# A change to a kernel

A Trainium2 kernel in raw Bass. Each change is traced through the code before it is run; then its result is given, and at the end why.

## The inputs

From the reference program:

~~~python
kernel_name = 'mk_sandwich_d2_jaxref_r8_34ea77'
~~~

The reference program's inputs, by name, type and shape:

~~~text
L0_attn_hidden_states: float32 [4, 512, 256]
L0_attn_Wq: float32 [256, 256]
L0_attn_Wk: float32 [256, 256]
L0_attn_Wv: float32 [256, 256]
L0_attn_Wb: float32 [256, 16]
L0_attn_o_norm_weight: float32 [16]
L0_attn_Wo: float32 [256, 256]
L0_ffn_w_router: float32 [64, 256]
L0_ffn_wg: float32 [64, 256, 176]
L0_ffn_wv: float32 [64, 256, 176]
L0_ffn_wo: float32 [64, 176, 256]
L0_ffn_swg: float32 [256, 176]
L0_ffn_swv: float32 [256, 176]
L0_ffn_swo: float32 [176, 256]
L1_attn_Wq: float32 [256, 256]
L1_attn_Wk: float32 [256, 256]
L1_attn_Wv: float32 [256, 256]
L1_attn_Wo: float32 [256, 256]
L1_ffn_w_gate: float32 [256, 1024]
L1_ffn_w_up: float32 [256, 1024]
L1_ffn_w_down: float32 [1024, 256]
~~~

## The kernel

This version passes the check below. Parts that the changes do not touch are left out, as marked.

~~~python
from contextlib import ExitStack
import concourse.bass as bass
import numpy as np
from concourse import mybir
F32 = mybir.dt.float32
BF16 = mybir.dt.bfloat16
I32 = mybir.dt.int32
U32 = mybir.dt.uint32
ALU = mybir.AluOpType
ACT = mybir.ActivationFunctionType
AX = mybir.AxisListType
ds = bass.ds
B, L, D = 4, 512, 256
T = B * L
P = 128
# ... lines 16 to 22 left out
C = 16
# ... lines 24 to 29 left out
XT = 160
NW = 8
ST = NT
MT = XT + ST
ZW = 1076
XW = D + 1 + 2 * TOPK
# ... lines 36 to 40 left out
for _name, _w in (("ident", P), ("pair", 2), ("eye16", DH), ("mask_a", C), ("mask_m", C), ("mean_blk", P),
                  ("heads", HP), ("causal", P), ("tri", P), ("ones", P), ("iota_e", NE), ("iota_p", 2),
                  ("k128", 16), ("cos", TB * DH // 2), ("sin", TB * DH // 2), ("shared", NT * (XW - D)), ("slots", MT),
# ... lines 44 to 47 left out
def constants():
# ... lines 49 to 74 left out
    put("slots", p[:, None] + P * np.arange(MT)[None])
    put("beyond", T + 1 + p[:, None])
    return c
class State:
    def __init__(self, nc, ctx):
# ... lines 80 to 85 left out
        self.rstd = ctx.enter_context(nc.sbuf_tensor("rstd", [P, NT], F32))
# ... lines 87 to 102 left out
def pipeline(eng, count, unroll, *stages):
    behind = max(lag for lag, _ in stages)
    first = -(-behind // unroll) * unroll
    passes = (count - first) // unroll
    def step(k, base):
        for lag, stage in stages:
            if 0 <= k - lag < count:
                stage(base + (k - lag), (k - lag) % unroll)
    for k in range(first):
        step(k, 0)
    with eng.Fori(0, passes) as c:
        for k in range(first, first + unroll):
            step(k, unroll * c)
    for k in range(first + unroll * passes, count + behind):
        step(k, 0)
# ... lines 118 to 143 left out
def finish_stats(nc, st, act, dve, eps_sem, root_sem, rstd_sem):
    if dve is not None:
        dve.tensor_scalar(st.rstd[:, :], st.mv[:, :, 1], EPS, None, ALU.add).then_inc(eps_sem, 1)
# ... lines 147 to 152 left out
def phase_update(nc, st, y, tag):
    with ExitStack() as ctx:
        sb, ps, sem = opener(nc, ctx, tag)
        eps, root, rstd = sem("eps"), sem("root"), sem("rstd")
        yn, xs, stat, agg = sem("yn"), sem("x"), sem("stat"), sem("agg")
# ... lines 158 to 164 left out
        def _(pool):
            for t in range(NT):
                pool.wait_ge(yn, t + 1)
                pool.tensor_tensor(st.x[:, t, :], st.x[:, t, :], y[:, t, :], ALU.add).then_inc(xs, 1)
        @block.vector
        def _(dve):
# ... lines 171 to 173 left out
            for t in range(NT + 2):
# ... lines 175 to 177 left out
                if t >= 2:
                    dve.wait_ge(xs, t - 1)
# ... lines 180 to 184 left out
def phase_delta_project(nc, st, w_in, qr, kvb, norms, wall, zeros):
    W = 3 * D + H
    VB = D + H
    with ExitStack() as ctx:
        sb, ps, sem = opener(nc, ctx, "dp")
        w_ld, eps, root, rstd = sem("w_ld"), sem("eps"), sem("root"), sem("rstd")
        xn_ok, xt_ps, xt_ok, proj = sem("xn"), sem("xt_ps"), sem("xt"), sem("proj")
# ... lines 192 to 206 left out
        def _(dve):
# ... lines 208 to 210 left out
            def normalise(n, k):
                dve.wait_ge(xt_ps, n + 1)
                dve.tensor_scalar(xn[:, k % 2, :], st.x[:, ds(n, 1), :], st.mv[:, ds(n, 1), 0],
                                  st.rstd[:, ds(n, 1)], ALU.subtract, ALU.mult).then_inc(xn_ok, 1)
            def finish(n, k):
                dve.wait_ge(sq_ok, n + 1)
                dve.tensor_reduce(norms[:, ds(n, 1), :], sq[:, k % 2, :].rearrange("p (h d) -> p h d", d=DH),
                                  AX.X, ALU.add).then_inc(ss_ok, 1)
                dve.wait_ge(tanh_ok, n + 3)
                dve.tensor_scalar(kvb[:, ds(n, 1), :, 2 * DH], th[:, k % 2, :], 0.5, 0.5,
                                  ALU.mult, ALU.add).then_inc(b_out, 1)
            pipeline(dve, NT, 2, (0, normalise), (2, finish))
        @block.tensor
        def _(pe):
            pe.sem_inc(xt_ps, 2)
            pe.wait_ge(w_ld, 16)
            def transposes(n, k):
# ... lines 228 to 231 left out
                last.then_inc(xt_ps, 1)
# ... lines 233 to 242 left out
            pipeline(pe, NT, 2, (0, transposes), (1, project))
        @block.scalar
        def _(act):
# ... lines 246 to 248 left out
            def take_xt(n, k):
                act.wait_ge(xt_ps, n + 3)
# ... lines 251 to 263 left out
            pipeline(act, NT, 2, (0, take_xt), (1, take))
# ... lines 265 to 356 left out
def phase_delta_scores(nc, st, kqt, kvb_dram, mkv, att):
    with ExitStack() as ctx:
        sb, ps, sem = opener(nc, ctx, "ds")
# ... lines 360 to 376 left out
        def _(act):
# ... lines 378 to 381 left out
            pipeline(act, NC_, 2, (0, copy_kq))
        @block.vector
        def _(dve):
# ... lines 385 to 393 left out
            pipeline(dve, NC_, 2, (0, expand_k), (1, take))
# ... lines 395 to 401 left out
        def _(pe):
# ... lines 403 to 413 left out
            pipeline(pe, NC_, 2, (0, scores))
def phase_delta_invert(nc, st, mkv, att, zeros, xs_dram, sum_dram, zero_sem):
    JB = 4
    NB = C // JB
    HC = 2 * HP
    with ExitStack() as ctx:
# ... lines 420 to 425 left out
        bank = [ps(f"bank{i}", [P, JB, P]) for i in range(2 * NB)]
        block = ctx.enter_context(nc.Block())
        @block.sync
        def _(sp):
            slots = xs_dram[0:XT * P, :].rearrange("(p r) d -> p (r d)", p=P)
# ... lines 431 to 439 left out
        def _(pe):
            for half in range(2):
                for jb in range(NB):
                    for j in range(JB):
                        last = pe.transpose(bank[half * NB + jb][:, j, :],
# ... lines 445 to 448 left out
            for half in range(2):
                pe.wait_ge(out_a, (half + 1) * NB // 2)
                pe.wait_ge(out_v, (half + 1) * NB // 2)
                for ib in range(NB):
                    for i in range(JB):
                        last = pe.transpose(bank[half * NB + ib][:, i, :],
                                            tt[:, ib * JB + i, half * HP:(half + 1) * HP, :], st.c("ident"))
                    last.then_inc(back, 1)
        def spread(eng, n, done):
            half, jb = n // NB, n % NB
# ... lines 459 to 464 left out
        def _(act):
            for n in range(0, 2 * NB, 2):
# ... lines 467 to 474 left out
        def _(dve):
            for n in range(1, 2 * NB, 2):
                spread(dve, n, out_v)
            dve.wait_ge(out_a, NB)
            dve.wait_ge(out_v, NB)
            dve.wait_ge(one, C)
            for i in range(1, C):
# ... lines 482 to 487 left out
                dve.tensor_reduce(tt[:, i, :, 0:i], terms, AX.X, ALU.add).then_inc(rows, 1)
            for n in range(2 * NB):
                half, ib = n // NB, n % NB
# ... lines 491 to 494 left out
def phase_delta_wy(nc, st, kqt, mkv, att, xt):
    with ExitStack() as ctx:
# ... lines 497 to 507 left out
        def _(pool):
# ... lines 509 to 511 left out
            pipeline(pool, NC_, 2, (0, expand_t))
        @block.scalar
        def _(act):
# ... lines 515 to 526 left out
            pipeline(act, NC_, 4, (0, copy_mk), (1, take_w))
        @block.vector
        def _(dve):
# ... lines 530 to 534 left out
            def take_x(n, u):
# ... lines 536 to 541 left out
            pipeline(dve, NC_, 4, (1, expand_w), (2, take_x))
        @block.tensor
        def _(pe):
# ... lines 545 to 563 left out
            pipeline(pe, NC_, 4, (0, w_part), (1, x_part))
# ... lines 565 to 641 left out
def phase_delta_out(nc, st, ot, wo_in, onw_in, y):
    with ExitStack() as ctx:
# ... lines 644 to 651 left out
        on = sb("on", [P, 2, HG, L])
# ... lines 653 to 666 left out
        def _(act):
# ... lines 668 to 678 left out
            def take_y(b, u):
# ... lines 680 to 682 left out
            pipeline(act, B, 2, (0, square), (0, take_root), (1, take_y))
        @block.vector
        def _(dve):
# ... lines 686 to 702 left out
            pipeline(dve, B, 2, (0, normalise), (1, take_stats))
# ... lines 704 to 707 left out
        def _(pe):
# ... lines 709 to 725 left out
            pipeline(pe, B, 2, (0, mean_squares), (1, project))
class Routing:
    def __init__(self, nc, ctx):
# ... lines 729 to 734 left out
        self.erow = sb("erow", [1, MT], I32)
        self.new = sb("new", [1, MT], I32)
        self.slot = sb("slot", [1, MT], I32)
def phase_route(nc, st, rt, wr_in, xna):
    with ExitStack() as ctx:
        sb, ps, sem = opener(nc, ctx, "ro")
        w_ld, eps, root, rstd = sem("w_ld"), sem("eps"), sem("root"), sem("rstd")
        xn_ok, xs_ok, xt_ps, xt_ok, l_ps, mx_ok, e_ok, rec, sc_ok, begun, top_ok, kept, idx_ok, idf_ok, hot_ok, sel_ok, cum_ok = (
            sem(n) for n in ("xn", "xs", "xt_ps", "xt", "l_ps", "mx", "e", "rec", "sc", "begun", "top", "kept", "idx", "idf", "hot",
# ... lines 744 to 765 left out
        def _(dve):
            dve.sem_inc(mx_ok, 2)
            dve.sem_inc(sc_ok, 2)
            dve.sem_inc(xt_ps, 2)
            finish_stats(nc, st, None, dve, eps, root, rstd)
            dve.memset(rt.cum[:, 0, :], 0.0).then_inc(cum_ok, 1)
            def normalise(n, u):
                dve.wait_ge(xt_ps, n + 1)
# ... lines 774 to 790 left out
            def index(n, u):
# ... lines 792 to 794 left out
                dve.max_index(idx[:, u, :], top[:, u, :], sc[:, u, :]).then_inc(idx_ok, 1)
            def to_float(n, u):
                dve.wait_ge(idx_ok, n + 1)
# ... lines 798 to 804 left out
            def any_choice(n, u):
                dve.wait_ge(hot_ok, n + 1)
                with nc.allow_low_precision("zeros and ones"):
                    dve.tensor_reduce(tile(n, rt.sel).rearrange("p o e -> p (o e)"),
                                      tile(n, rt.hot).rearrange("p o k e -> p e (o k)"), AX.X, ALU.add).then_inc(sel_ok, 1)
            def add_up(n, u):
                dve.wait_ge(sel_ok, n + 1)
                dve.wait_ge(cum_ok, n + 1)
                dve.tensor_tensor(tile(n + 1, rt.cum), tile(n, rt.cum), tile(n, rt.sel),
                                  ALU.add).then_inc(cum_ok, 1)
            pipeline(dve, NT, 2, (3, invert), (4, index), (0, normalise), (3, scale), (4, to_float), (2, row_max),
                     (3, largest), (4, one_hot), (5, any_choice), (6, add_up))
        @block.gpsimd
        def _(pool):
# ... lines 819 to 823 left out
            pipeline(pool, NT, 2, (0, copy))
        @block.tensor
        def _(pe):
            pe.wait_ge(w_ld, 16)
            def transposes(n, u):
# ... lines 829 to 832 left out
                last.then_inc(xt_ps, 1)
# ... lines 834 to 840 left out
            pipeline(pe, NT, 2, (0, transposes), (1, logits))
        @block.scalar
        def _(act):
# ... lines 844 to 846 left out
            def take_x(n, u):
                act.wait_ge(xt_ps, n + 3)
# ... lines 849 to 855 left out
            pipeline(act, NT, 2, (0, take_x), (2, exponentials))
def phase_dispatch(nc, st, rt, xna, xs_dram, zero_sem, n_zero):
    with ExitStack() as ctx:
# ... lines 859 to 870 left out
        erf = sb("erf", [1, MT])
        new = sb("new", [1, MT])
        run_ = sb("run", [1, MT])
        runi = sb("runi", [1, MT], I32)
        one = sb("one", [1, MT])
# ... lines 876 to 886 left out
        def _(sp):
            sp.dma_start(xs_dram[XT * P:MT * P, :].rearrange("(t p) d -> p t d", p=P), xna[:, :, :]).then_inc(sh_d, 16)
# ... lines 889 to 907 left out
        def _(dve):
# ... lines 909 to 912 left out
            dve.tensor_reduce(til[:, :], gt[:, :, :], AX.X, ALU.add).then_inc(til_ok, 1)
            dve.wait_ge(til_ok, 1)
            dve.tensor_tensor_scan(scan[:, :], st.c("ones")[:, 0:NE], til[:, :], 0.0, ALU.mult,
                                   ALU.add).then_inc(scan_ok, 1)
# ... lines 917 to 920 left out
            for i in range(2):
# ... lines 922 to 924 left out
                dve.tensor_reduce(ecol[:, i:i + 1], cmp_[:, i, :], AX.X, ALU.add).then_inc(ecol_ok, 1)
            dve.memset(erf[:, XT:MT], float(NE)).then_inc(erf_ok, 1)
# ... lines 927 to 931 left out
            dve.tensor_tensor(new[:, 1:MT], erf[:, 1:MT], erf[:, 0:MT - 1], ALU.not_equal).then_inc(new_ok, 1)
            dve.wait_ge(new_ok, 2)
            dve.tensor_copy(rt.new[:, :], new[:, :]).then_inc(er_ok, 1)
            dve.memset(one[:, :], 1.0).then_inc(new_ok, 1)
            dve.wait_ge(new_ok, 3)
            dve.tensor_tensor_scan(run_[:, :], one[:, :], new[:, :], 0.0, ALU.mult, ALU.add).then_inc(new_ok, 1)
            dve.wait_ge(new_ok, 4)
            dve.tensor_copy(runi[:, :], run_[:, :]).then_inc(new_ok, 1)
            dve.wait_ge(new_ok, 5)
            dve.tensor_scalar(rt.slot[:, :], runi[:, :], NW - 1, None, ALU.bitwise_and).then_inc(er_ok, 1)
            dve.wait_ge(base_ok, 2)
            with dve.Fori(0, NT // 2) as q:
                for u in range(2):
                    n = 2 * q + u
                    dve.wait_ge(r_ps, n + 1)
                    dve.tensor_tensor(posf[:, u, :], p_r[u][:, 0:NE], base[:, :], ALU.add).then_inc(posf_ok, 1)
                    dve.wait_ge(posf_ok, n + 3)
                    dve.tensor_tensor(prod[:, u], rt.hot[:, ds(n, 1)].rearrange("p o k e -> p (o k) e"),
                                      posf[:, u, :].unsqueeze(1).to_broadcast([P, TOPK, NE]),
                                      ALU.mult).then_inc(prod_ok, 1)
                    dve.wait_ge(prod_ok, n + 1)
                    dve.tensor_reduce(pos[:, u, 0:TOPK], prod[:, u], AX.X, ALU.add).then_inc(pos_ok, 1)
                    dve.wait_ge(pos_ok, n + 1)
                    dve.wait_ge(sent, n + 1)
                    dve.tensor_copy(posu[u][:, 0:TOPK], pos[:, u, 0:TOPK]).then_inc(posu_ok, 1)
                    dve.tensor_copy(stg[u][:, D + 1:D + 1 + TOPK], pos[:, u, 0:TOPK]).then_inc(posu_ok, 1)
        @block.scalar
        def _(act):
            with act.Fori(0, NT // 2) as q:
                for u in range(2):
                    n = 2 * q + u
                    act.wait_ge(sent, n + 1)
                    act.activation(stg[u][:, 0:D + 1], xna[:, ds(n, 1), 0:D + 1].rearrange("p o d -> p (o d)"),
                                   ACT.Copy).then_inc(stg_ok, 1)
                    act.activation(stg[u][:, D + 1 + TOPK:XW], rt.top[:, ds(n, 1), 0:TOPK].rearrange("p o k -> p (o k)"),
                                   ACT.Copy).then_inc(stg_ok, 1)
        @block.gpsimd
        def _(pool):
            pool.wait_ge(zero_sem, 16 * n_zero)
            with pool.Fori(0, NT // 2) as q:
                for u in range(2):
                    n = 2 * q + u
                    pool.wait_ge(posu_ok, 2 * n + 2)
                    pool.wait_ge(stg_ok, 2 * n + 2)
                    pool.sem_inc(begun, 1)
                    for k in range(TOPK):
                        pool.indirect_dma_start(xs_dram[0:XT * P, :],
                                                bass.IndirectOffsetOnAxis(posu[u][:, k:k + 1], 0),
                                                stg[u][:, :], None).then_inc(scat[u], 16)
                for u in range(2):
                    pool.wait_ge(scat[u], 16 * TOPK * (q + 1))
                    pool.sem_inc(sent, 1)
def phase_experts(nc, st, rt, xs_dram, sum_dram, zero_sem, n_zero, w_in):
    NB = 4
    YB = 8
    with ExitStack() as ctx:
        sb, ps, sem = opener(nc, ctx, "ex")
        ld_w = [sem(f"ld_w{i}") for i in range(NW)]
        ld_x = [sem(f"ld_x{i}") for i in range(NB)]
        added = [sem(f"added{i}") for i in range(2)]
        y_free, begun, mine_ok, part_ok, score_ok, none_ok, idx_ok = (
            sem(n) for n in ("y_free", "begun", "mine", "part", "score", "none", "idx"))
        xt_ps, xt_ok, gv_ps, sg_ok, h_ok, ht_ps, ht_ok, y_ps, y_ok, pad_ok = (
            sem(n) for n in ("xt_ps", "xt", "gv_ps", "sg", "h", "ht_ps", "ht", "y_ps", "y", "pad"))
        xs = sb("xs", [P, NB, XW])
        mine = sb("mine", [P, YB, TOPK])
        part = sb("part", [P, YB, TOPK])
        score = sb("score", [P, YB, 1])
        none = sb("none", [P, YB, 1])
        idx = [sb(f"idx{i}", [P, 1], U32) for i in range(YB)]
        w_ = sb("w", [P, NW, WX])
        xt = sb("xt", [P, 2, KD, P])
        sg = sb("sg", [P, 2, FE])
        h = sb("h", [P, 2, KF * P])
        ht = sb("ht", [P, 2, KF, P])
        y = [sb(f"y{i}", [P, D]) for i in range(YB)]
        p_x, p_gv, p_h, p_y = ([ps(f"p_{m}{i}", [P, 512]) for i in range(2)] for m in ("x", "gv", "h", "y"))
        block = ctx.enter_context(nc.Block())
        def slot(eng, n):
            return eng.value_load(rt.slot[0:1, ds(n, 1)], min_val=0, max_val=NW - 1)
        @block.gpsimd
# ... lines 1013 to 1022 stand in the diff
                    pool.sem_inc(y_free, 1)
                pool.wait_ge(y_ok, n + 3)
                pool.sem_inc(begun, 1)
# ... lines 1026 to 1032 stand in the diff
        def _(sp):
            sp.sem_inc(y_ps, NW)
            def load(n, k):
                e = sp.value_load(rt.erow[0:1, ds(n, 1)], min_val=0, max_val=NE)
                new = sp.value_load(rt.new[0:1, ds(n, 1)], min_val=0, max_val=1)
                w = slot(sp, n)
                sp.wait_ge(y_ps, n + 1)
                sp.dma_start(w_[:, ds(w, 1), :].rearrange("p o f -> p (o f)"),
                             w_in[ds(e, 1)].rearrange("o p f -> p (o f)"), cond=new).then_inc(ld_w[k], 16)
            pipeline(sp, MT, NW, (0, load))
        @block.tensor
        def _(pe):
            def h_part(n, k):
                pe.wait_ge(h_ok, n + 1)
                for c in range(KF):
                    last = pe.transpose(p_h[k % 2][:, c * P:(c + 1) * P], h[:, k % 2, c * P:(c + 1) * P], st.c("ident"))
                last.then_inc(ht_ps, 1)
            def x_part(n, k):
                pe.wait_ge(ld_x[k % NB], 4 * (n - k % NB) + 16)
                for c in range(KD):
                    last = pe.transpose(p_x[k % 2][:, c * P:(c + 1) * P], xs[:, k % NB, c * P:(c + 1) * P],
                                        st.c("ident"))
                last.then_inc(xt_ps, 1)
            def gv_part(n, k):
                w = slot(pe, n)
                pe.wait_ge(ld_w[k], 2 * (n - k) + 16)
                pe.wait_ge(xt_ok, n + 1)
                for c in range(KD):
                    last = pe.matmul(p_gv[k % 2][:, 0:2 * FE], xt[:, k % 2, c, :],
                                     w_[:, ds(w, 1), c * 2 * FE:(c + 1) * 2 * FE].rearrange("p o f -> p (o f)"),
                                     start=c == 0, stop=c == KD - 1)
                last.then_inc(gv_ps, 1)
            def y_part(n, k):
                w = slot(pe, n)
                pe.wait_ge(ht_ok, n + 1)
                pe.wait_ge(y_ok, n + 1)
                for c in range(KF):
                    own = slice(KD * 2 * FE + c * D, KD * 2 * FE + (c + 1) * D)
                    last = pe.matmul(p_y[k % 2][:, 0:D], ht[:, k % 2, c, :],
                                     w_[:, ds(w, 1), own].rearrange("p o f -> p (o f)"),
                                     start=c == 0, stop=c == KF - 1)
                last.then_inc(y_ps, 1)
# ... lines 1075 to 1080 stand in the diff
                               ACT.Copy).then_inc(xt_ok, 1)
            def gate(n, k):
                act.wait_ge(gv_ps, n + 1)
                act.activation(sg[:, k % 2, :], p_gv[k % 2][:, 0:FE], ACT.Silu).then_inc(sg_ok, 1)
            def take_h(n, k):
                act.wait_ge(ht_ps, n + 3)
# ... lines 1087 to 1093 stand in the diff
            dve.sem_inc(y_ok, 2)
            dve.sem_inc(y_free, YB)
            dve.sem_inc(idx_ok, NB)
            dve.wait_ge(pad_ok, 1)
            def gate(n, k):
                dve.wait_ge(sg_ok, n + 1)
                dve.wait_ge(ht_ps, n + 1)
                dve.tensor_tensor(h[:, k % 2, 0:FE], sg[:, k % 2, :], p_gv[k % 2][:, FE:2 * FE], ALU.mult).then_inc(h_ok, 1)
            def take_y(n, k):
                dve.wait_ge(y_ps, n + NW + 1)
                dve.wait_ge(y_free, n + 1)
                dve.tensor_scalar(y[k][:, :], p_y[k % 2][:, 0:D], score[:, k, :], None, ALU.mult).then_inc(y_ok, 1)
            def match(n, k):
                dve.wait_ge(ld_x[k % NB], 4 * (n - k % NB) + 16)
                dve.tensor_tensor(mine[:, k, :], xs[:, k % NB, D + 1:D + 1 + TOPK],
                                  st.c("slots")[:, ds(n, 1)].to_broadcast([P, TOPK]), ALU.is_equal).then_inc(mine_ok, 1)
                dve.tensor_scalar(none[:, k, :], xs[:, k % NB, D:D + 1], 0.0, st.c("beyond"),
                                  ALU.is_equal, ALU.mult).then_inc(none_ok, 1)
            def weigh(n, k):
                dve.wait_ge(mine_ok, n + 1)
                dve.tensor_tensor(part[:, k, :], mine[:, k, :], xs[:, k % NB, D + 1 + TOPK:XW], ALU.mult).then_inc(part_ok, 1)
            def find(n, k):
                dve.wait_ge(part_ok, n + 1)
                dve.wait_ge(none_ok, n + 1)
                dve.tensor_reduce(score[:, k, :], part[:, k, :], AX.X, ALU.add).then_inc(score_ok, 1)
# ... lines 1119 to 1125 stand in the diff
        y_ok, stat, agg = (sem(n) for n in ("y", "stat", "agg"))
        ld = [[sem(f"ld{i}_{b}") for b in range(B)] for i in range(2)]
        more = sb("more", [P, NT, D])
        stats = sb("stats", [P, NT, 6])
        block = ctx.enter_context(nc.Block())
        @block.sync
        def _(sp):
            for b in range(B):
                for i, dst in enumerate((yout, more)):
                    sp.dma_start(dst[:, b * TB:(b + 1) * TB, :],
                                 sum_dram[i][b * L:(b + 1) * L, :].rearrange("(t p) d -> p t d", p=P)
                                 ).then_inc(ld[i][b], 16)
            for i in range(2):
                for b in range(B):
                    sp.wait_ge(ld[i][b], 16)
        @block.vector
        def _(dve):
            for b in range(B):
                for i in range(2):
                    dve.wait_ge(ld[i][b], 16)
                own = slice(b * TB, (b + 1) * TB)
                dve.tensor_tensor(yout[:, own, :], yout[:, own, :], more[:, own, :], ALU.add).then_inc(y_ok, 1)
                dve.wait_ge(y_ok, b + 1)
                for n in range(b * TB, (b + 1) * TB):
                    dve.bn_stats(stats[:, n, :], yout[:, n, :]).then_inc(stat, 1)
            dve.wait_ge(stat, NT)
            for n in range(NT):
                dve.bn_aggr(st.mv[:, n, :], stats[:, n, :]).then_inc(agg, 1)
class AttentionData:
    def __init__(self, nc, ctx):
        def sb(name, shape):
            return ctx.enter_context(nc.sbuf_tensor(f"ad_{name}", shape, F32))
        self.qt = sb("qt", [P, HG, T])
        self.kt = sb("kt", [P, HG, T])
        self.v = sb("v", [P, NT, H, DH])
def phase_attention_project(nc, st, ad, w_in):
    with ExitStack() as ctx:
        sb, ps, sem = opener(nc, ctx, "ap")
        w_ld, eps, root, rstd = (sem(n) for n in ("w_ld", "eps", "root", "rstd"))
        xn_ok, xt_ps, xt_ok, qk_ps, rot_in, rot_ok, qkt_ps, v_out, qkt_out = (
            sem(n) for n in ("xn", "xt_ps", "xt", "qk_ps", "rot_in", "rot", "qkt_ps", "v_out", "qkt_out"))
        w = sb("w", [P, KD, 3 * D])
        xn = sb("xn", [P, 2, D])
        xt = sb("xt", [P, 2, KD, P])
        rc = sb("rc", [P, 2, 2 * D])
        rs = sb("rs", [P, 2, 2 * D])
        qk = sb("qk", [P, 2, 2 * D])
        p_x, p_qk, p_v, p_t = ([ps(f"p_{m}{i}", [P, 512]) for i in range(2)] for m in ("x", "qk", "v", "t"))
        block = ctx.enter_context(nc.Block())
        @block.sync
        def _(sp):
            sp.dma_start(w[:, :, :], w_in).then_inc(w_ld, 16)
            sp.wait_ge(w_ld, 16)
        @block.vector
        def _(dve):
            finish_stats(nc, st, None, dve, eps, root, rstd)
            def normalise(n, k):
                dve.wait_ge(xt_ps, n + 1)
                dve.tensor_scalar(xn[:, k % 2, :], st.x[:, ds(n, 1), :], st.mv[:, ds(n, 1), 0],
                                  st.rstd[:, ds(n, 1)], ALU.subtract, ALU.mult).then_inc(xn_ok, 1)
            def rotate(n, k):
                dve.wait_ge(qk_ps, n + 3)
                dve.wait_ge(rot_ok, 2 * n + 2)
                src = p_qk[k % 2][:, :].rearrange("p (h j s) -> p h j s", h=2 * H, s=2)
                for dst, name in ((rc, "cos"), (rs, "sin")):
                    table = st.c(name)[:, k * DH // 2:(k + 1) * DH // 2]
                    for s in range(2):
                        dve.tensor_tensor(dst[:, k % 2, :].rearrange("p (h j s) -> p h j s", h=2 * H, s=2)[..., s],
                                          src[..., s], table.unsqueeze(1).to_broadcast([P, 2 * H, DH // 2]),
                                          ALU.mult).then_inc(rot_in, 1)
            pipeline(dve, NT, TB, (0, normalise), (2, rotate))
        @block.gpsimd
        def _(pool):
            pool.sem_inc(rot_ok, 4)
            def combine(n, k):
                pool.wait_ge(rot_in, 4 * n + 12)
                pool.wait_ge(qkt_ps, n + 1)
                c, s, o = (a[:, k % 2, :].rearrange("p (m e) -> p m e", e=2) for a in (rc, rs, qk))
                pool.tensor_tensor(o[:, :, 0], c[:, :, 0], s[:, :, 1], ALU.subtract).then_inc(rot_ok, 1)
                pool.tensor_tensor(o[:, :, 1], s[:, :, 0], c[:, :, 1], ALU.add).then_inc(rot_ok, 1)
            pipeline(pool, NT, TB, (0, combine))
        @block.scalar
        def _(act):
# ... lines 1209 to 1212 left out
            def take_x(n, k):
                act.wait_ge(xt_ps, n + 3)
# ... lines 1215 to 1227 left out
            pipeline(act, NT, TB, (0, take_x), (1, take_v), (3, take_qk))
        @block.tensor
        def _(pe):
            pe.sem_inc(xt_ps, 2)
# ... lines 1232 to 1235 left out
            def x_part(n, k):
# ... lines 1237 to 1240 left out
                last.then_inc(xt_ps, 1)
# ... lines 1242 to 1257 left out
            pipeline(pe, NT, TB, (0, x_part), (1, qkv_part), (3, qkt_part))
# ... lines 1259 to 1282 left out
        on = sb("on", [P, HG, P])
# ... lines 1284 to 1455 left out
def phase_ffn(nc, st, wgu_in, wd_in, y):
    FQ = FF // 4
    with ExitStack() as ctx:
        sb, ps, sem = opener(nc, ctx, "ff")
        w_ld, wd_ld, eps, root, rstd, stat, agg = (sem(n) for n in ("w_ld", "wd_ld", "eps", "root", "rstd", "stat", "agg"))
        xn_ok, xt_ps, xt_ok, g_ps, u_ps, sg_ok, h_ok, abs_ok, c_ok, ef_ok, s_ok, k_ok, ht_ps, ht_ok, y_ps, y_ok = (
            sem(n) for n in ("xn", "xt_ps", "xt", "g_ps", "u_ps", "sg", "h", "abs", "c", "ef", "s", "k",
# ... lines 1463 to 1491 left out
        def _(dve):
            dve.sem_inc(xt_ps, 2)
# ... lines 1494 to 1498 left out
            def normalise(n, u):
                dve.wait_ge(xt_ps, n + 1)
                dve.tensor_scalar(xn[:, u, :], st.x[:, ds(n, 1), :], st.mv[:, ds(n, 1), 0], st.rstd[:, ds(n, 1)],
                                  ALU.subtract, ALU.mult).then_inc(xn_ok, 1)
            def gate(n, u):
# ... lines 1504 to 1527 left out
            pipeline(dve, NT, 2, (0, normalise), (3, compare), (2, gate), (3, select), (5, take_stats))
# ... lines 1529 to 1532 left out
        def _(pool):
            pool.sem_inc(k_ok, 5)
            def sums(n, u):
                c, e = cm[:, u], ef[:, u]
                pool.wait_ge(c_ok, 4 * n + 9)
                pool.tensor_tensor(e[:, 0], c[:, 1], c[:, 2], ALU.add).then_inc(ef_ok, 1)
                for s in range(2):
                    pool.tensor_tensor(e[:, 1, s], c[:, 1, s], c[:, 2, 1 - s], ALU.add).then_inc(ef_ok, 1)
                pool.wait_ge(ef_ok, 3 * n + 7)
                pool.wait_ge(k_ok, 4 * n + 1)
                pool.tensor_tensor(sm[:, u, 0], c[:, 0, 0], e[:, 0, 0], ALU.add).then_inc(s_ok, 1)
                pool.tensor_tensor(sm[:, u, 1], e[:, 0, 1], c[:, 0, 0], ALU.subtract).then_inc(s_ok, 1)
                pool.tensor_tensor(sm[:, u, 2], c[:, 0, 1], e[:, 1, 0], ALU.subtract).then_inc(s_ok, 1)
                pool.tensor_tensor(sm[:, u, 3], c[:, 0, 1], e[:, 1, 1], ALU.add).then_inc(s_ok, 1)
            pipeline(pool, NT, 2, (3, sums))
        @block.scalar
        def _(act):
# ... lines 1550 to 1557 left out
            def take_x(n, u):
                act.wait_ge(xt_ps, n + 3)
                act.wait_ge(u_ps, 2 * n + 1)
                act.activation(xt[:, u], p_t[:, 0:D].rearrange("p (c t) -> p c t", c=KD), ACT.Copy).then_inc(xt_ok, 1)
            def take_h(n, u):
# ... lines 1563 to 1567 left out
            def gate(n, u):
# ... lines 1569 to 1578 left out
            def take_y(n, u):
                act.wait_ge(y_ps, n + 3)
                act.activation(y[:, ds(n, 1), :].rearrange("p o d -> p (o d)"), p_y[:, 0:D], ACT.Copy).then_inc(y_ok, 1)
            pipeline(act, NT, 2, (1, take_x), (4, take_h), (2, gate), (2, magnitudes), (4, take_y))
        @block.tensor
        def _(pe):
            pe.wait_ge(w_ld, 16)
            pe.wait_ge(wd_ld, 16)
            def x_part(n, u):
# ... lines 1588 to 1591 left out
                last.then_inc(xt_ps, 1)
# ... lines 1593 to 1615 left out
            pipeline(pe, NT, 2, (1, x_part), (4, h_part), (2, gu_part), (4, y_part))
def phase_last(nc, st, y, out):
    with ExitStack() as ctx:
        sb, ps, sem = opener(nc, ctx, "la")
        eps, root, rstd, yn, xs, o_d, cp = (sem(n) for n in ("eps", "root", "rstd", "yn", "x", "out", "copied"))
# ... lines 1621 to 1625 left out
        def _(dve):
            finish_stats(nc, st, None, dve, eps, root, rstd)
            for t in range(NT):
# ... lines 1629 to 1631 left out
                dve.tensor_tensor(st.x[:, t, :], st.x[:, t, :], y[:, t, :], ALU.add).then_inc(xs, 1)
        @block.sync
        def _(sp):
            for b in range(B):
                sp.wait_ge(xs, TB * (b + 1))
# ... lines 1637 to 1639 left out
def build(nc, x, cst, w_dp, wo_d, onw, w_r, w_x, w_at, wo_a, w_gu, w_down, out):
    kvb_dram = nc.dram_tensor("kvb_dram", (T, H, KVW), F32, kind="Internal").ap()
    xs_dram = nc.dram_tensor("xs_dram", (MT * P, XW), F32, kind="Internal").ap()
    sum_dram = [nc.dram_tensor(f"sum{i}_dram", (T + P, D), F32, kind="Internal").ap() for i in range(2)]
    with ExitStack() as ctx:
# ... lines 1645 to 1648 left out
        with ExitStack() as until_dispatch:
# ... lines 1650 to 1653 left out
            with ExitStack() as delta:
# ... lines 1655 to 1664 left out
                phase_delta_invert(nc, st, mkv, att, zeros, xs_dram, sum_dram, zero_sem)
# ... lines 1666 to 1673 left out
            with ExitStack() as dispatch:
                xna = sb(dispatch, "xna", [P, NT, XW])
                phase_route(nc, st, rt, w_r, xna)
                phase_dispatch(nc, st, rt, xna, xs_dram, zero_sem, n_zero)
            phase_experts(nc, st, rt, xs_dram, sum_dram, zero_sem, n_zero, w_x)
# ... lines 1679 to 1720 left out
~~~

## The check

Each version is built for the chip and then run in the instruction-level simulator with its race detector on. The run must end, and the outputs must be finite and agree with the reference within bounds. A version can fail by a data race, a semaphore race, a deadlock, NaN or inf, wrong values, a read of memory that it has not written, or a refusal by the build. The simulator fills memory that was never written with NaN and refuses most reads of bytes that still belong to an earlier tile. The race detector takes semaphore waits and drains, with what follows from them, as order. Queue order serves between TensorE's matmuls and transposes, except in the row-tile case below; on another engine it does not order a compute instruction's write after an earlier compute instruction's read, whatever the distance. It also counts as data races, when nothing orders them, two engines on one PSUM bank and 32-partition quadrant, reads included; two matmuls from different row tiles of one tiling mode into one bank and quadrant; and two Pool instructions in which different Q7 cores both read or both write the same 16 partitions, the cores being counted from each operand's start partition. A wait on an engine's compute instruction covers its earlier compute instructions. Most reads of SBUF or PSUM bytes last written under another tensor's name are refused, padding included.

## Change 1, to the kernel above

~~~diff
--- before.py
+++ after.py
@@ -1013,10 +1013,6 @@
         def _(pool):
             pool.sem_inc(xt_ps, NB)
             pool.memset(h[:, :, FE:KF * P], 0.0).then_inc(pad_ok, 1)
-            def load(n, k):
-                pool.wait_ge(xt_ps, n + 1)
-                pool.wait_ge(idx_ok, n + 1)
-                pool.dma_start(xs[:, k % NB, :], xs_dram[ds(n * P, P), :]).then_inc(ld_x[k % NB], 16)
             def add(n, k):
                 if not (isinstance(n, int) and n < 2):
                     pool.wait_ge(added[k % 2], 8 * (n - k % 2))
@@ -1026,7 +1022,7 @@
                 pool.indirect_dma_start(sum_dram[k % 2], bass.IndirectOffsetOnAxis(idx[k][:, 0:1], 0), y[k][:, :], None,
                                         compute_op=ALU.add).then_inc(added[k % 2], 16)
             pool.wait_ge(zero_sem, 16 * n_zero)
-            pipeline(pool, MT, YB, (0, load), (5, add))
+            pipeline(pool, MT, YB, (0, add))
             for done in added:
                 pool.wait_ge(done, 8 * MT)
         @block.sync
@@ -1075,6 +1071,10 @@
             pipeline(pe, MT, NW, (3, h_part), (0, x_part), (1, gv_part), (4, y_part))
         @block.scalar
         def _(act):
+            def load(n, k):
+                act.wait_ge(xt_ps, n + 1)
+                act.wait_ge(idx_ok, n + 1)
+                act.dma_start(xs[:, k, :], xs_dram[ds(n * P, P), :]).then_inc(ld_x[k], 16)
             def take_x(n, k):
                 act.wait_ge(xt_ps, n + NB + 1)
                 act.activation(xt[:, k % 2], p_x[k % 2][:, 0:D].rearrange("p (c t) -> p c t", c=KD),
@@ -1087,7 +1087,7 @@
                 act.wait_ge(y_ps, n + NW - 1)
                 act.activation(ht[:, k % 2], p_h[k % 2][:, 0:KF * P].rearrange("p (c t) -> p c t", c=KF),
                                ACT.Copy).then_inc(ht_ok, 1)
-            pipeline(act, MT, NB, (3, take_h), (0, take_x), (1, gate))
+            pipeline(act, MT, NB, (5, take_h), (2, take_x), (3, gate), (0, load))
         @block.vector
         def _(dve):
             dve.sem_inc(ht_ps, 2)
@@ -1119,7 +1119,7 @@
                 dve.wait_ge(y_free, n + 1)
                 dve.scalar_tensor_tensor(idx[k][:, :], xs[:, k % NB, D:D + 1], -1.0, none[:, k, :],
                                          ALU.add, ALU.add).then_inc(idx_ok, 1)
-            pipeline(dve, MT, YB, (1, match), (1, gate), (1, weigh), (4, take_y), (1, find))
+            pipeline(dve, MT, YB, (0, match), (1, gate), (0, weigh), (4, take_y), (0, find))
 def phase_combine(nc, st, sum_dram, yout):
     with ExitStack() as ctx:
         sb, ps, sem = opener(nc, ctx, "cb")
~~~

### Trace

1. The diff, hunk by hunk.
 - Hunk 1 removes Pool's `load` (waits on `xt_ps` and `idx_ok`, DMA into `xs`, increment of `ld_x[k % NB]`).
 - Hunk 2 makes Pool's pipeline `(0, add)` in place of `(0, load), (5, add)`, unroll YB = 8.
 - Hunk 3 adds `load` to ACT, with slot `xs[:, k, :]` and semaphore `ld_x[k]`.
 - Hunk 4 makes ACT's lags `take_h` 5, `take_x` 2, `gate` 3, `load` 0, unroll NB = 4.
 - Hunk 5 moves DVE's `match`, `weigh` and `find` from lag 1 to lag 0.

2. Do the moved loads keep their slots and counts? On ACT k runs 0..3, so `xs[:, k, :]` is slot n % 4. PE and DVE wait `ld_x[k % NB]` for `4 * (n - k % NB) + 16`: n = 0 gives 16, n = 4 gives 32, n = 175 (k % 4 = 3) gives 704 = 44·16. Slot 3 receives 44 loads, so the counts agree. The Trainium skill's DMA page says that only the full 16 means all data landed; two loads on one semaphore never overlap, because load n waits `xt_ps >= n + 1` (x_part(n−4)) and `idx_ok >= n + 1` (find(n−4)), both of which follow load n−4's arrival. A plain fp32 copy from ACT is legal.

3. Does the reuse of `xs` hold? x_part(n−4) is the PE reader. find(n−4) follows match and weigh of n−4 by `mine_ok` and `part_ok`/`none_ok`. Both readers are covered. On the DRAM side, dispatch ends with Pool waiting `scat[u]`; the barrier between blocks is not printed, and the `sh_d` wait is left out.

4. Can the new lags deadlock? ACT step k runs take_h(k−5), take_x(k−2), gate(k−3), load(k). load(k) needs find(k−4), at DVE step k−4, after gate(k−5) and take_y(k−8). gate(k−5) needs ACT's gate(k−5), issued at ACT step k−2. take_y(k−8) needs y_part(k−8) at PE step k−4, after gv_part(k−5), whose take_x(k−5) is at ACT step k−3. take_h(k−5) needs h_part(k−5) at PE step k−2, whose x_part operand was loaded earlier. Every need points to an earlier ACT step; no cycle.

5. Pool's pipeline, by hand. Before: behind = 5, first = 8, so add(0), add(1) and add(2) came from the Python prologue with int n. After: behind = 0, first = 0, passes = 176 // 8 = 22, no prologue and no tail. Every n is `8 * c + k`, a loop expression, never an int.

6. What does that do to the guard `if not (isinstance(n, int) and n < 2):`? It is now true for all n, including 0 and 1. The wait is harmless there: `8 * (n - k % 2)` is 0. But `pool.sem_inc(y_free, 1)` stands under the same `if`, so add(0) and add(1) each give a credit they did not give before.

7. Are those credits covered elsewhere? DVE starts `y_free` at YB = 8. Before, add(2) waited `added[0] >= 16` (add 0 landed) and raised `y_free` to 9; find(8) and take_y(8) wait `n + 1` = 9. Now add(0) raises it to 9 before its own `pool.wait_ge(y_ok, n + 3)` and before its DMA is issued. add(1) makes 10, add(2) makes 11.

8. Follow find(8), at DVE step 8. `dve.wait_ge(y_free, n + 1)` passes at 9, then it writes `idx[0]`. add(0) reads `idx[0]` and `y[0]` in its indirect DMA. DVE's other waits in its pipeline (`ld_x`, `sg_ok`, `ht_ps`, `y_ps`, its own semaphores) lead to ACT and PE, neither of which waits on `added`. Nothing orders that write after the DMA's read. take_y(8) overwrites `y[0]` on the same insufficient 9. In the middle, find(80) needs 81, given by add(72) before its DMA, which reads the same `idx[0]`; the shift persists.

9. Is it also a semaphore race? add(0)'s credit is unordered with DVE's `dve.sem_inc(y_free, YB)`. DVE's own 8 precedes all its waits, so 1..8 are met by it anyway, and 9 needs both increments. A strict detector might still object to the two unordered increments.

10. Weighing: loads, counts and lags close. The two extra `y_free` credits remove the only order between add(n)'s DMA and the rewrite of `idx` and `y` eight tiles later, on every schedule. The forecast is a data race, first on `idx[0]` between find(8) and add(0), with a semaphore complaint about `y_free` as the lesser possibility.

Verdict before the run: it fails with a data race (chance of passing: 4 in 100).

### Result

The version failed with a data race.

~~~text
RaceCondition: Single-core race (core 0)
WRITE(ex_idx0) without proper synchronization with prior op READ(ex_idx0) that updates ex_added0 to 16, but this WRITE only waited on ex_added0 >= 0 since its last clear or decrement (52 increments before that are not counted).
Prior Instruction I-4042 :  PL DMACopy out=[dt.float32@sum0_dram_set:[[256, 2176], [1, 256]]] in=[dt.float32@ex_y0_set:[[256, 128], [1, 256]], dt.uint32@ex_idx0_set:[[1, 128], [1, 1]], R[Pool_last_index_4040]] queue=qPoolDynamic mode=Copy oob_is_err=True cce_op=AluOpType.add single_packet=False ant_dge_precooked=False  update:S[ex_added0]+=16
Current Instruction I-5922 : DVE TensorScalarPtr wait:S[ex_y_free]>=R[DVE_tmp_5907] out=[dt.uint32@ex_idx0_set:[[1, 128], [1, 1]]] in=[dt.float32@ex_xs_set+256:[[1076, 128], [1, 1]], -1, dt.float32@ex_none_set:[[8, 128], [1, 1]]] op0=AluOpType.add reverse0=False op1=AluOpType.add reverse1=False apply_transpose=False is_tensor_scalar_addr=False is_scalar_tensor_tensor=True is_tensor_tensor_scan=False negate_second_output=False  update:S[ex_idx]++1
~~~

## Trying a fix

Steps 5 to 8 found it. I-4042 is add(0), taking `ex_added0` to 16; I-5922 is find(8), ordered only behind add(0)'s own wait for 0. The repair must deny add(0) and add(1) credits; restoring lag 5 unrolls both with integer n, covering `idx` and `y`.

~~~diff
--- before.py
+++ after.py
@@ -1023,5 +1023,5 @@
                                         compute_op=ALU.add).then_inc(added[k % 2], 16)
             pool.wait_ge(zero_sem, 16 * n_zero)
-            pipeline(pool, MT, YB, (0, add))
+            pipeline(pool, MT, YB, (5, add))
             for done in added:
                 pool.wait_ge(done, 8 * MT)
~~~

With lag 5, `first` is 8 and add(0) to add(2) run with integer n; 21 passes and a tail of five complete 176 adds. The ninth credit then comes from add(2), after add(0) landed. The `added` totals stay 8 * MT each. The remaining risk is a fault in the moved ACT loads or DVE lags that the first message hid; the relative lags of `take_h`, `take_x` and `gate` are unchanged, so passing is likely. Chance of passing: 89 in 100.

The patched version passed the check.

The run confirms that lag 5 on `add` closes the race and that no second fault stood behind it in the simulator (not run on a chip). The patch cures the fault, giving up only the lag of 0. "must deny add(0) and add(1) credits" is too strong: starting `y_free` at `YB - 2` would fix the count too (not run).

## Why change 1 failed

A credit that frees a slot must follow the completion of the DMA that reads it. The Trainium skill's DMA page gives only the full completion semaphore as proof that a DMA is done. Before the change, lag 5 peeled add(0) and add(1) as integers, so the guard held their credits back. On a chip, the DVE write could change the offsets before the DMA reads them (not run).

The trace in hindsight. The forecast was right. Steps 5 to 8 decided it.

Step 8 is wrong about `y[0]`: take_y(8) runs at DVE step 12, after find(10) has waited for 11, which add(2) gives only once add(0) has landed. Step 10's `y` is therefore too broad: only take_y(174) and take_y(175) have no such later find before them, and the rewrite of `idx` is the general fault.

Step 9's semaphore doubt is not reported by the message: DVE's own 8 precedes all its waits, so find(0)'s wait for 1 is met by it anyway, whether or not add(0)'s credit has come. In the patched version the first credit is in add(2), behind add(0)'s wait on `y_ok`, whose count of 3 DVE reaches only after its own `y_free` increment. The patched version keeps the ACT loads and their new lags, so steps 2 to 4 stand for the simulator. Step 3 leaned on the unprinted barrier between blocks.

To carry over. When a stage's lag in a software pipeline is changed, recount which trips are still peeled as Python integers, and test every `isinstance(n, int)` guard: here it held back two slot credits as well as a wait.
